# Two adaptive-layernorm layers: state-space scan, feed-forward, chunked gated attention and expert MLP

A Trainium2 kernel in raw Bass, and a series of changes to it. Each change is traced through the code, then its result is given.

The kernel carries 1,024 tokens of 256 features through two layers, with one instruction stream per engine and named semaphores as the only order between engines. Layer 0 runs a 16-state scan and a gated low-rank feed-forward. Layer 1 runs attention in eight chunks of 128 tokens, a gate-up-down projection and a mixture of experts walked in 25 column chunks for each half of the tokens. SBUF tensors live in nested scopes whose bytes later scopes reuse, and some names, such as `ffn0_t` and `sq`, are views of `xn`. All matrix products land in `ps`, eight PSUM banks of 512 fp32 columns, which the phases share; ACT and DVE empty the banks and Pool takes elementwise work in SBUF.

## The inputs

The reference program's inputs, by name, type and shape:

~~~text
L0_attn_hidden_states: float32 [1, 1024, 256]
L0_attn_in_proj_w: float32 [1024, 256]
L0_attn_conv_w: float32 [512, 1, 4]
L0_attn_conv_b: float32 [512]
L0_attn_x_proj_w: float32 [160, 512]
L0_attn_dt_proj_w: float32 [512, 128]
L0_attn_dt_proj_b: float32 [512]
L0_attn_A_log: float32 [512, 16]
L0_attn_D: float32 [512]
L0_attn_out_proj_w: float32 [256, 512]
L0_ffn_weight: float32 [256, 256]
L0_ffn_gate_w: float32 [8, 256]
L0_ffn_A_w: float32 [8, 16, 256]
L0_ffn_B_w: float32 [8, 256, 16]
L0_c: float32 [1, 256]
L0_wmod: float32 [256, 1536]
L1_attn_norm1_w: float32 [256]
L1_attn_wq: float32 [256, 128]
L1_attn_wk: float32 [256, 128]
L1_attn_wv: float32 [256, 256]
L1_attn_w_ig: float32 [256, 8]
L1_attn_b_ig: float32 [8]
L1_attn_w_fg: float32 [256, 8]
L1_attn_b_fg: float32 [8]
L1_attn_w_og: float32 [256, 256]
L1_attn_mh_w: float32 [256]
L1_attn_w_out: float32 [256, 256]
L1_attn_norm2_w: float32 [256]
L1_attn_w_gate: float32 [256, 1024]
L1_attn_w_up: float32 [256, 1024]
L1_attn_w_down: float32 [1024, 256]
L1_ffn_gate_w: float32 [16, 256]
L1_ffn_w1: bfloat16 [16, 176, 256]
L1_ffn_w2: bfloat16 [16, 256, 176]
L1_ffn_w3: bfloat16 [16, 176, 256]
L1_ffn_sw1: bfloat16 [352, 256]
L1_ffn_sw2: bfloat16 [256, 352]
L1_ffn_sw3: bfloat16 [352, 256]
L1_c: float32 [1, 256]
L1_wmod: float32 [256, 1536]
~~~

## The kernel

This version passes the check below. Parts that the changes do not touch are left out, as marked.

~~~python
from contextlib import ExitStack
import concourse.bass as bass
from concourse import mybir
P = 128
T = 1024
D = 256
KC = D // P
TC = T // P
HT = 512
NH = T // HT
HC = HT // P
E = 512
EC = E // P
NS = 16
TAPS = 4
R0 = 128
E0, RL = 8, 16
H, DV = 8, 32
QR = 32
HG = 2
VE = DV + 1
FF = 1024
FC = FF // P
E1 = 16
IC = 25
QD = 32
WS = 64.0
LN_EPS, RMS_EPS = 1e-5, 1e-6
CAP = 15.0
ALU = mybir.AluOpType
ACT = mybir.ActivationFunctionType
AX_X = mybir.AxisListType.X
# ... lines 33 to 35 left out
def adaln_two_layers(nc, d, out):
    ctx = ExitStack()
    with ctx:
        def sem(name):
            return ctx.enter_context(nc.semaphore(name))
        def sbt(stack, name, shape, dt=F32):
            return stack.enter_context(nc.sbuf_tensor(name, shape, dt))
        x = sbt(ctx, "x", [P, TC, D])
        xn = sbt(ctx, "xn", [P, TC, D])
        hT = sbt(ctx, "hT", [P, KC, T])
        tmpx = sbt(ctx, "tmpx", [P, 2, D])
        ident = sbt(ctx, "ident", [P, P])
        ones = sbt(ctx, "ones", [P, P])
        sel = sbt(ctx, "sel", [P, 2 * NS, P], BF16)
        zero16 = sbt(ctx, "zero16", [P, HT], BF16)
        st = sbt(ctx, "st", [P, TC, 6])
# ... lines 52 to 63 left out
        small0 = sbt(ctx, "small0", [P, EC, TAPS + 3])
        alog = sbt(ctx, "alog", [P, NS, EC])
        aneg = sbt(ctx, "aneg", [P, NS, EC])
        carry = sbt(ctx, "carry", [P, NS, EC])
        rev = sbt(ctx, "rev", [P, E1])
        small1 = sbt(ctx, "small1", [P, 2, KC])
        wf0 = sbt(ctx, "wf0", [P, KC, D + E0 + P])
        wlb = sbt(ctx, "wlb", [P, D])
        wo0 = sbt(ctx, "wo0", [P, EC, D])
        ffn0_t = xn[:, 0:HC, :].rearrange("p c d -> p (c d)").rearrange("p (c r) -> p c r", r=P)
        ffn0_tT = xn[:, HC:TC, :].rearrange("p c d -> p (c d)")
        sq = xn[:, :, :].rearrange("p c d -> p (c d)").rearrange("p (k t) -> p k t", k=KC)
        hoT = sq
        ffn0_t = xn[:, 0:HC, :].rearrange("p c d -> p (c d)").rearrange("p (c r) -> p c r", r=P)
        ffn0_tT = xn[:, HC:TC, :].rearrange("p c d -> p (c d)")
        sq = xn[:, :, :].rearrange("p c d -> p (c d)").rearrange("p (k t) -> p k t", k=KC)
        hoT = sq
        ffn0_t = xn[:, 0:HC, :].rearrange("p c d -> p (c d)").rearrange("p (c r) -> p c r", r=P)
        ffn0_tT = xn[:, HC:TC, :].rearrange("p c d -> p (c d)")
        sq = xn[:, :, :].rearrange("p c d -> p (c d)").rearrange("p (k t) -> p k t", k=KC)
        hoT = sq
        ffn0_t = xn[:, 0:HC, :].rearrange("p c d -> p (c d)").rearrange("p (c r) -> p c r", r=P)
        ffn0_tT = xn[:, HC:TC, :].rearrange("p c d -> p (c d)")
        sq = xn[:, :, :].rearrange("p c d -> p (c d)").rearrange("p (k t) -> p k t", k=KC)
        hoT = sq
        ffn0_t = xn[:, 0:HC, :].rearrange("p c d -> p (c d)").rearrange("p (c r) -> p c r", r=P)
        ffn0_tT = xn[:, HC:TC, :].rearrange("p c d -> p (c d)")
        sq = xn[:, :, :].rearrange("p c d -> p (c d)").rearrange("p (k t) -> p k t", k=KC)
        hoT = sq
        ffn0_t = xn[:, 0:HC, :].rearrange("p c d -> p (c d)").rearrange("p (c r) -> p c r", r=P)
        ffn0_tT = xn[:, HC:TC, :].rearrange("p c d -> p (c d)")
        sq = xn[:, :, :].rearrange("p c d -> p (c d)").rearrange("p (k t) -> p k t", k=KC)
        hoT = sq
        ffn0_t = xn[:, 0:HC, :].rearrange("p c d -> p (c d)").rearrange("p (c r) -> p c r", r=P)
        ffn0_tT = xn[:, HC:TC, :].rearrange("p c d -> p (c d)")
        sq = xn[:, :, :].rearrange("p c d -> p (c d)").rearrange("p (k t) -> p k t", k=KC)
        hoT = sq
        ffn0_t = xn[:, 0:HC, :].rearrange("p c d -> p (c d)").rearrange("p (c r) -> p c r", r=P)
        ffn0_tT = xn[:, HC:TC, :].rearrange("p c d -> p (c d)")
        sq = xn[:, :, :].rearrange("p c d -> p (c d)").rearrange("p (k t) -> p k t", k=KC)
        hoT = sq
        ffn0_t = xn[:, 0:HC, :].rearrange("p c d -> p (c d)").rearrange("p (c r) -> p c r", r=P)
        ffn0_tT = xn[:, HC:TC, :].rearrange("p c d -> p (c d)")
        sq = xn[:, :, :].rearrange("p c d -> p (c d)").rearrange("p (k t) -> p k t", k=KC)
        hoT = sq
        gl = sbt(ctx, "gl", [P, TC, E1])
        ga_ = sbt(ctx, "ga_", [P, TC, E1])
        gb_ = sbt(ctx, "gb_", [P, TC, E1])
        gc_ = sbt(ctx, "gc_", [P, TC, E1])
        gr = sbt(ctx, "gr", [P, 6, TC])
        mixer = ExitStack()
        win = sbt(mixer, "win", [P, KC, 2 * E])
        wx = sbt(mixer, "wx", [P, EC, R0 + 3 * QD])
        wdt = sbt(mixer, "wdt", [P, E])
        hc = sbt(mixer, "hc", [P, EC, T])
# ... lines 119 to 121 left out
        bcp = sbt(mixer, "bcp", [P, T], BF16)
        with ExitStack() as first:
            wmod = sbt(first, "wmod", [P, 2, KC, 6 * D])
        with ExitStack() as before:
            hpad = sbt(before, "hpad", [P, EC, T + TAPS - 1])
            cv = sbt(before, "cv", [P, EC, T])
            dtr = sbt(before, "dtr", [P, T])
            bch = sbt(before, "bch", [P, T], BF16)
            bcr = sbt(before, "bcr", [P, T])
        with ExitStack() as during:
            pb = sbt(during, "pb", [P, 4, EC, HT])
            dA = sbt(during, "dA", [P, 2, EC, HT])
            bsb = sbt(during, "bsb", [P, 2, HT])
            csb = sbt(during, "csb", [P, 2, HT])
        mixer.close()
        layer1 = ExitStack()
        w1 = sbt(layer1, "w1", [P, KC, IC * P], BF16)
        w3 = sbt(layer1, "w3", [P, KC, IC * P], BF16)
        w2 = sbt(layer1, "w2", [P, IC, D], BF16)
        selx = sbt(layer1, "selx", [P, IC, P], BF16)
        wg1 = sbt(layer1, "wg1", [P, KC, E1])
        wout1 = sbt(layer1, "wout1", [P, KC, D])
        wg = sbt(layer1, "wg", [P, KC, FF])
        wu = sbt(layer1, "wu", [P, KC, FF])
        sg = sbt(layer1, "sg", [P, TC, D])
        with ExitStack() as attn:
            selr = sbt(attn, "selr", [P, HG, P], BF16)
            bif = sbt(attn, "bif", [P, 2 * H])
            mhw = sbt(attn, "mhw", [P, D])
            qT = sbt(attn, "qT", [P, HG, T])
            kT = sbt(attn, "kT", [P, HG, T])
            vext = sbt(attn, "vext", [P, TC, H, VE])
            zif = sbt(attn, "zif", [P, TC, 2 * H])
            zt = sbt(attn, "zt", [P, TC, 2 * H])
            lw = sbt(attn, "lw", [P, 4, TC, H])
            gp = sbt(attn, "gp", [P, T], BF16)
            agt = sbt(attn, "agt", [P, 3, TC, H])
            rbc = sbt(attn, "rbc", [P, H, TC])
# ... lines 160 to 200 left out
        ps = ctx.enter_context(nc.psum_tensor("ps", [P, 8, HT], F32))
        def banks(b, n, rows=P):
            return ps[0:rows, b:b + n, :].rearrange("p b f -> p (b f)")
        def over(ap, shape):
            return ap.broadcast_to(shape)
# ... lines 206 to 228 left out
        def _(sp):
            def load(dst, name, signal):
                sp.dma_start(dst, d[name]).then_inc(s[signal], 16)
            xv = d["x"].rearrange("(c p) f -> p c f", p=P)
            sp.dma_start(x[:, 0:HC, :], xv[:, 0:HC, :]).then_inc(s["ld_x0"], 16)
            sp.dma_start(x[:, HC:TC, :], xv[:, HC:TC, :]).then_inc(s["ld_x1"], 16)
            load(ident[:], "ident", "ld_const")
            load(sel[:], "sel", "ld_const")
            load(rev[:], "rev", "ld_const")
            load(small1[:], "norm_w", "ld_const")
            load(win[:], "win", "ld_win")
            load(small0[:], "small0", "ld_mix")
            load(alog[:], "alog", "ld_mix")
            load(wx[:], "wx", "ld_mix")
            load(wdt[:], "wdt", "ld_mix")
            load(wo0[:], "wo0", "ld_ffn0")
            load(wf0[:], "wf0", "ld_ffn0")
            load(wlb[:], "wlb", "ld_ffn0")
            sp.wait_ge(s["out_mm"], TC)
            for dst, name in ((wq, "wq"), (wk, "wk"), (wvif, "wvif"), (wog, "wog"), (selr, "selr"), (bif, "bif"),
                              (mhw, "mhw"), (wout1, "wout1")):
                load(dst[:], name, "ld_attn")
            load(wg[:], "wg", "ld_gateup")
            load(wu[:], "wu", "ld_gateup")
            for dst, name in ((w1, "w1"), (w3, "w3"), (w2, "w2"), (selx, "selx"), (wg1, "wg1")):
                load(dst[:], name, "ld_moe")
            sp.wait_ge(s["hoT_ready"], 4)
            load(wd[:], "wd", "ld_down")
            ov = out.rearrange("(c p) f -> p c f", p=P)
            for th in range(NH):
                sp.wait_ge(s["x_out"], th + 1)
                sp.dma_start(ov[:, th * HC:(th + 1) * HC, :], x[:, th * HC:(th + 1) * HC, :]).then_inc(s["stored"], 16)
            sp.wait_ge(s["stored"], 16 * NH)
        @block.tensor
        def _(pe):
            mm = nc.tensor.matmul
            def clear(b):
                return mm(ps[:, b, :], zero16[:, 0:P], zero16[:, :], start=True, stop=False)
            pe.wait_ge(s["ld_mod"], 48)
# ... lines 268 to 282 left out
            def ln_transposes(n):
                for th in range(NH):
                    pe.wait_ge(s["ln_norm"], TC * n + HC * (th + 1))
                    for k in range(KC):
                        for c in range(HC):
                            last = nc.tensor.transpose(ps[:, 2 * k + th, c * P:(c + 1) * P],
                                                       xn[:, th * HC + c, k * P:(k + 1) * P], ident[:])
                    last.then_inc(s["ln_T"], 1)
# ... lines 291 to 323 left out
            for th in range(NH):
# ... lines 325 to 331 left out
                def bcast(n, r):
                    mm(ps[:, 4 + r % 2, :], sel[:, n, :], half, start=True, stop=True)
                    mm(ps[:, 6 + r % 2, :], sel[:, n + NS, :], half, start=True, stop=True)\
                        .then_inc(s["bcast_ready"], 1)
                def sums(it, r, last_one):
                    pe.wait_ge(s["cmul_dve"], it + 1)
                    pe.wait_ge(s["cmul_pool"], it + 1)
                    for j in range(EC):
                        last = mm(ps[:, j, :], ident[:], pb[:, r, j, :], start=False, stop=last_one)
                    last.then_inc(s["sum_done"], 1)
# ... lines 342 to 346 left out
                def group(i, last_group):
                    for r in range(4):
                        n = 4 * i + r
                        it = NS * th + n
                        if not (last_group and r >= 2):
                            pe.wait_ge(s["bsb_ready"], it + 1)
                            pe.wait_ge(s["cmul_dve"], it + 1)
                            bcast(n + 2, r)
                        sums(it, r, last_group and r == 3)
                with pe.Fori(0, NS // 4 - 1) as i:
                    group(i, False)
                group(NS // 4 - 1, True)
            pe.wait_ge(s["ld_ffn0"], 48)
            for c in range(TC):
# ... lines 361 to 367 left out
                last.then_inc(s["out_mm"], 1)
            ln_transposes(1)
            pe.wait_ge(s["ln_h"], 8)
            for c in range(TC):
                for k in range(KC):
                    last = mm(ps[:, 4 + c // 2, (c % 2) * 136:(c % 2) * 136 + 136], hT[:, k, c * P:(c + 1) * P],
                              wf0[:, k, D:D + E0 + P], start=k == 0, stop=k == KC - 1)
            last.then_inc(s["f0_mm"], 1)
            for c in range(TC):
                if c % 2 == 0:
                    clear(c // 2)
                for k in range(KC):
                    mm(ps[:, c // 2, (c % 2) * D:(c % 2 + 1) * D], hT[:, k, c * P:(c + 1) * P], wf0[:, k, 0:D],
                       start=False, stop=False)
            pe.wait_ge(s["f0_t"], 1)
            for c in range(TC):
                last = nc.tensor.transpose(ps[:, 4 + c // HC, (c % HC) * P:(c % HC + 1) * P], ffn0_t[:, c, :], ident[:])
            last.then_inc(s["f0_T"], 1)
            pe.wait_ge(s["f0_tT"], 1)
            for c in range(TC):
                last = mm(ps[:, c // 2, (c % 2) * D:(c % 2 + 1) * D], ffn0_tT[:, c * P:(c + 1) * P], wlb[:, :],
                          start=False, stop=c % 2 == 1)
            last.then_inc(s["f0_lora"], 1)
            ln_transposes(2)
            def feature_sums(b):
                for th in range(NH):
                    for k in range(KC):
                        last = mm(ps[:, b + th, :], ones[:], sq[:, k, th * HT:(th + 1) * HT],
                                  start=k == 0, stop=k == KC - 1)
                return last
            pe.wait_ge(s["sq_ready"], KC)
# ... lines 399 to 430 left out
            for a, row in enumerate((rowA, rowG, rowM)):
                for c in range(TC):
                    col = (a * TC + c) * H
                    last = nc.tensor.transpose(ps[:, 4, col:col + H], row[0:H, c * P:(c + 1) * P], ident[0:H, 0:H])
            last.then_inc(s["tok_T"], 1)
            pe.wait_ge(s["row_parts"], 1)
            ends = gp[:, P - 1:T:P]
            for h in range(H):
                mm(ps[:, 5, h * TC:(h + 1) * TC], sel[:, h, :], ends, start=True, stop=True)
            for g in range(HG):
                last = mm(ps[:, 5, (H + g) * TC:(H + g + 1) * TC], selr[:, g, :], ends, start=True, stop=True)
            last.then_inc(s["rr_mm"], 1)
            for c in range(TC):
                for g in range(HG):
                    col = (c % 2) * D + g * P
                    last = nc.tensor.transpose(ps[:, c // 2, col:col + P], kT[:, g, c * P:(c + 1) * P], ident[:])
            last.then_inc(s["kT_T"], 1)
            for c in range(TC):
                if c % 2 == 0:
                    pe.wait_ge(s["ks_ready"], c // 2 + 1)
                for h in range(H):
                    g, r = h // 4, h % 4
                    col = (c % 4) * HG * VE + g * VE
                    last = mm(ps[QD * r:QD * (r + 1), 6 + c // 4, col:col + VE], ks[:, c, h, :], vext[:, c, h, :],
                              start=True, stop=True)
                last.then_inc(s["state_mm"], 1)
            def g_rows(c):
                if c:
                    pe.wait_ge(s["arg_ready"], c)
                for r in range(4):
                    for g in range(HG):
                        col = (r % 2) * D + g * P
                        last = mm(ps[:, 4 + r // 2, col:col + P], sel[:, 4 * g + r, :], gp[:, c * P:(c + 1) * P],
                                  start=True, stop=True)
                last.then_inc(s["g_mm"], 1)
            def scores(c):
                if c:
                    pe.wait_ge(s["inter_used"], c)
                    pe.wait_ge(s["state_done"], c)
                for g in range(HG):
                    for r in range(4):
                        rows = slice(QD * r, QD * (r + 1))
                        last = mm(ps[:, r, g * P:(g + 1) * P], kT[rows, g, c * P:(c + 1) * P],
                                  qT[rows, g, c * P:(c + 1) * P], start=True, stop=True)
                if c:
                    for g in range(HG):
                        for r in range(4):
                            rows = slice(QD * r, QD * (r + 1))
                            col = D + g * VE
                            last = mm(ps[:, r, col:col + VE], qT[rows, g, c * P:(c + 1) * P],
                                      states[rows, c - 1, g, :], start=True, stop=True)
                last.then_inc(s["s_mm"], 1)
            def intra(c):
                pe.wait_ge(s["pr_ready"], c + 1)
                if c == 0:
                    pe.wait_ge(s["state_done"], TC - 1)
                if c >= 2:
                    pe.wait_ge(s["num_ready"], c - 1)
                for h in range(H):
                    last = mm(ps[:, 6 + c % 2, h * VE:(h + 1) * VE], pr[:, h % 4, h // 4, :], vext[:, c, h, :],
                              start=True, stop=True)
                last.then_inc(s["intra_mm"], 1)
            pe.wait_ge(s["ks_ready"], 4)
            pe.wait_ge(s["w_exp"], 1)
            g_rows(0)
            for c in range(TC):
                scores(c)
                if c + 1 < TC:
                    g_rows(c + 1)
                intra(c)
            for th in range(NH):
                pe.wait_ge(s["ho_ready"], th + 1)
                for k in range(KC):
                    for c in range(HC):
                        last = nc.tensor.transpose(ps[:, 2 * k + th, c * P:(c + 1) * P],
                                                   ho_tok[:, th * HC + c, k * P:(k + 1) * P], ident[:])
                last.then_inc(s["ho_T"], 1)
            pe.wait_ge(s["hoT_ready"], 4)
            for m in range(KC):
                for th in range(NH):
                    for k in range(KC):
                        last = mm(ps[:, 4 + 2 * m + th, :], wout1[:, k, m * P:(m + 1) * P],
                                  hoT[:, k, th * HT:(th + 1) * HT], start=k == 0, stop=k == KC - 1)
                last.then_inc(s["wo_mm"], 1)
            pe.wait_ge(s["sq2_ready"], KC)
            feature_sums(0).then_inc(s["ss2_mm"], 1)
            pe.wait_ge(s["h2_ready"], KC)
            pe.wait_ge(s["ld_gateup"], 32)
            for f in range(FC):
                b = 4 * (f % 2)
                if f >= 2:
                    pe.wait_ge(s["gg_ready"], f - 1)
                for w, o in ((wg, 0), (wu, 2)):
                    for th in range(NH):
                        for k in range(KC):
                            last = mm(ps[:, b + o + th, :], w[:, k, f * P:(f + 1) * P], h2T[:, k, th * HT:(th + 1) * HT],
                                      start=k == 0, stop=k == KC - 1)
                last.then_inc(s["gu_mm"], 1)
            pe.wait_ge(s["ld_down"], 16)
            pe.wait_ge(s["gg_ready"], FC)
            for c in range(TC):
                clear(c)
                for k in range(KC):
                    mm(ps[:, c, k * P:(k + 1) * P], x1T[:, k, c * P:(c + 1) * P], ident[:], start=False, stop=False)
                for f in range(FC):
                    last = mm(ps[:, c, 0:D], gg[:, f, c * P:(c + 1) * P], wd[:, f, :], start=False, stop=f == FC - 1)
                last.then_inc(s["down_mm"], 1)
            ln_transposes(3)
            pe.wait_ge(s["ln_h"], 16)
            pe.wait_ge(s["ld_moe"], 80)
            for c in range(TC):
                for k in range(KC):
                    last = mm(ps[:, 4, c * E1:(c + 1) * E1], hT[:, k, c * P:(c + 1) * P], wg1[:, k, :],
                              start=k == 0, stop=k == KC - 1)
            last.then_inc(s["z1_mm"], 1)
            pe.wait_ge(s["dw_ready"], 1)
            for c in range(TC):
                last = nc.tensor.transpose(ps[0:3 * QD, 6 + c // HC, (c % HC) * P:(c % HC + 1) * P], dwx[:, c, :], ident[:])
            last.then_inc(s["dw_T"], 1)
            pe.wait_ge(s["dw_parts"], 1)
            pe.wait_ge(s["h_split"], 1)
            for th in range(NH):
                half = slice(th * HT, (th + 1) * HT)
                def up(ic, r):
                    for w, b in ((w1, 2), (w3, 4)):
                        for k in range(KC):
                            for part in range(2):
                                mm(ps[:, b + r, :], w[:, k, bass.ts(ic, P)], h16[:, part, k, half],
                                   start=(k == 0 and part == 0), stop=(k == KC - 1 and part == 1))
                    mm(ps[:, 6 + r, :], selx[:, ic, :], dwp[:, half], start=True, stop=True).then_inc(s["up_mm"], 1)
                def down(ic, r, last_one):
                    pe.wait_ge(s["glo_ready"], IC * th + ic + 1)
                    for c in range(HC):
                        for part in range(2):
                            last = mm(ps[:, c // 2, (c % 2) * D:(c % 2 + 1) * D], g16[:, r, part, c * P:(c + 1) * P],
                                      w2[:, ic, :], start=False,
                                      stop=last_one and c % 2 == 1 and part == 1)
                    last.then_inc(s["acc_mm"], 1)
                if th:
                    pe.wait_ge(s["g_ready"], IC * th)
                    pe.wait_ge(s["x_out"], th)
                for b in range(2):
                    clear(b)
                def pair(i, first):
                    for r in range(2):
                        if not (first and r == 0):
                            pe.wait_ge(s["g_ready"], IC * th + 2 * i + r)
                        up(2 * i + r + 1, 1 - r)
                        down(2 * i + r, r, False)
                up(0, 0)
                if th == 0:
                    pair(0, True)
                with pe.Fori(1 if th == 0 else 0, IC // 2) as i:
                    pair(i, False)
                down(IC - 1, 0, True)
        @block.scalar
        def _(act):
            A = nc.scalar.activation
            step = [0]
            def then(ins):
                step[0] += 1
                ins.then_inc(s["act_step"], 1)
                act.wait_ge(s["act_step"], step[0])
# ... lines 594 to 598 left out
            def layernorm(n, layer, shift, scale):
                act.wait_ge(s["ln_var"], n + 1)
                A(sd[:], ve[:], ACT.Sqrt).then_inc(s["ln_sd"], 1)
                for th in range(NH):
                    act.wait_ge(s["ln_T"], NH * n + th + 1)
                    for k in range(KC):
                        A(hT[:, k, th * HT:(th + 1) * HT], ps[:, 2 * k + th, :], ACT.Identity,
                          bias=modc[:, layer, shift, k:k + 1], scale=modc[:, layer, scale, k:k + 1])\
                            .then_inc(s["ln_h"], 1)
# ... lines 608 to 636 left out
            for th in range(NH):
                half = slice(th * HT, (th + 1) * HT)
                def group(i, first):
                    for r in range(4):
                        it = NS * th + 4 * i + r
# ... lines 642 to 651 left out
                        if free:
                            act.wait_ge(s["cmul_pool"], it - 1)
                        A(csb[:, r % 2, :], ps[:, 6 + r % 2, :], ACT.Copy).then_inc(s["bsb_ready"], 1)
                if th == 0:
                    group(0, True)
# ... lines 657 to 661 left out
            act.wait_ge(s["f0_T"], 1)
            A(ffn0_tT, banks(4, 2), ACT.Copy).then_inc(s["f0_tT"], 1)
            layernorm(2, 1, 0, 1)
            act.wait_ge(s["ln_h"], 12)
            for k in range(KC):
                A(sq[:, k, :], hT[:, k, :], ACT.Square).then_inc(s["sq_ready"], 1)
            act.wait_ge(s["ss_mm"], 1)
            A(kT[:, 0, :], banks(4, 2), ACT.Sqrt, scale=1.0 / D, bias=eps[:, 0:1]).then_inc(s["rms_sd"], 1)
            for g in range(HG):
                act.wait_ge(s["q_mm"], g + 1)
                nc.scalar.mul(qT[:, g, :], banks(2 * g, 2), 0.25).then_inc(s["q_sb"], 1)
            for c in range(TC):
                act.wait_ge(s["v_mm"], c + 1)
# ... lines 675 to 695 left out
            for th in range(NH):
                act.wait_ge(s["ho_T"], th + 1)
                for k in range(KC):
                    A(hoT[:, k, th * HT:(th + 1) * HT], ps[:, 2 * k + th, :], ACT.Copy).then_inc(s["hoT_ready"], 1)
            for k in range(KC):
                act.wait_ge(s["x1_ready"], k + 1)
                if k == 0:
                    act.wait_ge(s["wo_mm"], KC)
                A(sq[:, k, :], x1T[:, k, :], ACT.Square).then_inc(s["sq2_ready"], 1)
            act.wait_ge(s["ss2_mm"], 1)
            A(sil[:, 0, :], banks(0, 2), ACT.Sqrt, scale=1.0 / D, bias=eps[:, 0:1]).then_inc(s["rms2_sd"], 1)
            act.wait_ge(s["h2_ready"], KC)
            for f in range(FC):
                act.wait_ge(s["gu_mm"], f + 1)
                if f >= 2:
# ... lines 711 to 714 left out
            A(ga_[:].rearrange("p c e -> p (c e)"), ps[:, 4, 0:TC * E1], ACT.Exp, scale=-1.0).then_inc(s["z1_exp"], 1)
            for th in range(NH):
                def silu(ic, r, first):
                    m = IC * th + ic
                    act.wait_ge(s["up_mm"], m + 1)
                    if not first:
                        act.wait_ge(s["g_ready"], m - 1)
                    A(sa_[:, r, :], ps[:, 2 + r, :], ACT.Silu).then_inc(s["moe_sil"], 1)
                silu(0, 0, th == 0)
                if th == 0:
                    silu(1, 1, True)
                    silu(2, 0, False)
                with act.Fori(1 if th == 0 else 0, IC // 2) as i:
                    silu(2 * i + 1, 1, False)
                    silu(2 * i + 2, 0, False)
        @block.gpsimd
        def _(pool):
            tt = nc.gpsimd.tensor_tensor
            nc.gpsimd.memset(ones[:], 1.0).then_inc(s["ones_ready"], 1)
            nc.gpsimd.memset(zero16[:], 0.0).then_inc(s["ones_ready"], 1)
            nc.gpsimd.memset(eps[:], RMS_EPS).then_inc(s["ones_ready"], 1)
            pool.wait_ge(s["mod_mm"], 1)
            nc.gpsimd.memset(hpad[:, :, 0:TAPS - 1], 0.0).then_inc(s["zeroed"], 1)
            pool.wait_ge(s["zeroed"], 1)
            nc.gpsimd.memset(bcp[3 * QD:P, :], 0.0).then_inc(s["zeroed"], 1)
            pool.wait_ge(s["zeroed"], 2)
            nc.gpsimd.memset(carry[:], 0.0).then_inc(s["zeroed"], 1)
# ... lines 742 to 746 left out
            for th in range(NH):
                half = slice(th * HT, (th + 1) * HT)
                def dbu(it, r, first):
                    pool.wait_ge(s["bsb_ready"], it + 1)
                    if not first:
                        pool.wait_ge(s["sum_done"], it - 3)
                    tt(pb[:, r], u[:, :, half], over(bsb[:, r % 2, :].unsqueeze(1), [P, EC, HT]), ALU.mult)\
                        .then_inc(s["dbu_done"], 1)
                def cmul(it, r):
                    if th == 0:
                        pool.wait_ge(s["carry_saved"], it + 1)
                    else:
                        pool.wait_ge(s["scan_done"], it + 1)
                    tt(pb[:, r, EC - 1, :], pb[:, r, EC - 1, :], csb[:, r % 2, :], ALU.mult).then_inc(s["cmul_pool"], 1)
                def group(i, first, last_group):
                    for r in range(4):
                        it = NS * th + 4 * i + r
                        if not (last_group and r == 3):
                            dbu(it + 1, (r + 1) % 4, first and r < 3)
                        cmul(it, r)
# ... lines 767 to 774 left out
            pool.wait_ge(s["out_mm"], TC)
            nc.gpsimd.memset(vext[:, :, :, DV:VE], 1.0).then_inc(s["v_ones"], 1)
            pool.wait_ge(s["v_ones"], 1)
            nc.gpsimd.memset(gp[3 * QD:P, :], 0.0).then_inc(s["v_ones"], 1)
            pool.wait_ge(s["v_ones"], 2)
            pool.wait_ge(s["v_mm"], TC)
            nc.gpsimd.memset(lif[:], 0.0).then_inc(s["rows_zero"], 1)
            pool.wait_ge(s["rows_zero"], 1)
            nc.gpsimd.memset(rowM[0:3 * QD, :], 0.0).then_inc(s["rows_zero"], 1)
            pool.wait_ge(s["rows_zero"], 2)
            pool.wait_ge(s["o_sb"], TC)
# ... lines 786 to 795 left out
            pool.wait_ge(s["dwx_zero"], 1)
            nc.gpsimd.memset(dwp[3 * QD:P, :], 0.0).then_inc(s["dwx_zero"], 1)
            pool.wait_ge(s["dwx_zero"], 2)
            wide = dwx[:].rearrange("p c (q e) -> p c q e", q=3)
# ... lines 800 to 802 left out
                def low_part(ic, r):
                    m = IC * th + ic
                    pool.wait_ge(s["ghi_ready"], m + 1)
                    tt(g16[:, r, 1, :], gh1[:, r, :], g16[:, r, 0, :], ALU.subtract).then_inc(s["glo_ready"], 1)
# ... lines 807 to 811 left out
        def _(dve):
            V = nc.vector
            step = [0]
            def then(ins):
                step[0] += 1
                ins.then_inc(s["dve_step"], 1)
                dve.wait_ge(s["dve_step"], step[0])
            dve.wait_ge(s["c_silu"], 1)
            V.tensor_copy(scb[:], over(scs[:].unsqueeze(3), [P, 2, KC, P])).then_inc(s["c_wide"], 1)
            def layernorm(n):
                for c in range(TC):
                    if n == 0:
                        dve.wait_ge(s["ld_x0" if c < HC else "ld_x1"], 16)
                    last = V.bn_stats(st[:, c, :], x[:, c, :])
                then(last)
# ... lines 827 to 862 left out
            def three_parts(dst, src, high, rest, done):
                a, b, c = (slice(QD * q, QD * (q + 1)) for q in range(3))
                then(V.tensor_copy(high[0:3 * QD], src))
                V.tensor_copy(dst[a], high[a])
                then(V.tensor_tensor(rest[0:3 * QD], src, high[0:3 * QD], ALU.subtract))
                V.tensor_copy(dst[b], rest[b])
                then(V.tensor_copy(high[c], rest[c]))
                V.tensor_tensor(dst[c], rest[c], high[c], ALU.subtract).then_inc(done, 1)
# ... lines 871 to 915 left out
            def add_to_x(c, psum, g):
                then(V.tensor_tensor(tmpx[:], psum, over(g.unsqueeze(1), [P, 2, D]), ALU.mult))
                then(V.tensor_tensor(x[:, c:c + 2, :], x[:, c:c + 2, :], tmpx[:], ALU.add))
# ... lines 919 to 925 left out
                def wide(a):
                    return over(a.unsqueeze(2), [P, TC, e])
# ... lines 928 to 965 left out
            def rmsnorm(dst, src, which, sd_, inv, ready):
                then(V.reciprocal(inv, sd_))
                for k in range(KC):
                    V.scalar_tensor_tensor(dst[:, k, :], src[:, k, :], small1[:, which, k:k + 1], inv,
                                           ALU.mult, ALU.mult).then_inc(ready, 1)
# ... lines 971 to 1026 left out
            for c in range(TC - 1):
                dve.wait_ge(s["state_mm"], 4 * (c // 4) + 4)
                for g in range(HG):
# ... lines 1030 to 1033 left out
                    else:
                        last = V.scalar_tensor_tensor(states[:, c, g, :], states[:, c - 1, g, :], dec[:, g, c:c + 1], add,
                                                      ALU.mult, ALU.add)
                last.then_inc(s["state_done"], 1)
                dve.wait_ge(s["state_done"], c + 1)
            def heads(a):
                return a.rearrange("p (g r) -> p r g", g=HG)
            def exponent(c):
                dve.wait_ge(s["g_mm"], c + 1)
                V.tensor_tensor(arg[:, c % 2], over(heads(agt[:, 0, c, :]).unsqueeze(3), [P, 4, HG, P]),
                                banks(4, 2).rearrange("p (r g t) -> p r g t", r=4, g=HG), ALU.subtract)\
                    .then_inc(s["arg_ready"], 1)
            def gather(c):
                dve.wait_ge(s["intra_mm"], c + 1)
                own = ps[:, 6 + c % 2, 0:H * VE].rearrange("p (h v) -> p h v", h=H)
                if c == 0:
                    V.tensor_copy(num[:, c], own).then_inc(s["num_ready"], 1)
                else:
                    V.tensor_tensor(num[:, c], num[:, c], own, ALU.add).then_inc(s["num_ready"], 1)
            exponent(0)
            for c in range(TC):
# ... lines 1055 to 1060 left out
                last = V.tensor_tensor(pr[:], ps[:, 0:4, 0:D].rearrange("p r (g t) -> p r g t", g=HG), arg[:, c % 2],
                                       ALU.mult)
                last.then_inc(s["pr_ready"], 1)
                if c:
                    V.tensor_tensor(num[:, c].rearrange("p (g r) v -> p r g v", g=HG),
                                    ps[:, 0:4, D:D + HG * VE].rearrange("p r (g v) -> p r g v", g=HG),
                                    over(heads(wqt[:, c, :]).unsqueeze(3), [P, 4, HG, VE]), ALU.mult)\
                        .then_inc(s["inter_used"], 1)
                    gather(c - 1)
                else:
                    dve.wait_ge(s["pr_ready"], 1)
                    dve.sem_inc(s["inter_used"], 1)
            dve.wait_ge(s["inter_used"], TC)
            gather(TC - 1)
            dve.wait_ge(s["num_ready"], TC)
            dve.wait_ge(s["enm_ready"], 1)
            nv = num[:].rearrange("p c h v -> p (c h) v")
# ... lines 1078 to 1094 left out
            for m in range(KC):
                dve.wait_ge(s["wo_mm"], m + 1)
                V.tensor_tensor(x1T[:, m, :], hT[:, m, :], banks(4 + 2 * m, 2), ALU.add).then_inc(s["x1_ready"], 1)
            dve.wait_ge(s["x1_ready"], KC)
            dve.wait_ge(s["rms2_sd"], 1)
# ... lines 1100 to 1109 left out
            dve.wait_ge(s["down_mm"], TC)
            V.tensor_copy(h16[:, 0], hT[:]).then_inc(s["h_hi"], 1)
            dve.wait_ge(s["h_hi"], 1)
            V.tensor_tensor(h16[:, 1], hT[:], h16[:, 0], ALU.subtract).then_inc(s["h_split"], 1)
            dve.wait_ge(s["z1_exp"], 1)
            then(V.tensor_scalar(gl[:], ga_[:], 1.0, None, ALU.add))
# ... lines 1116 to 1122 left out
            dve.wait_ge(s["dw_T"], 1)
            three_parts(dwp, banks(6, 2, 3 * QD), dwh, dwr, s["dw_parts"])
            for th in range(NH):
                def gated(ic, r, first):
                    m = IC * th + ic
                    dve.wait_ge(s["moe_sil"], m + 1)
                    V.tensor_tensor(sa_[:, r, :], sa_[:, r, :], ps[:, 4 + r, :], ALU.mult).then_inc(s["moe_prod"], 1)
                    dve.wait_ge(s["moe_prod"], m + 1)
                    if not first:
                        dve.wait_ge(s["glo_ready"], m - 1)
                    V.tensor_tensor(gh1[:, r, :], sa_[:, r, :], ps[:, 6 + r, :], ALU.mult).then_inc(s["g_ready"], 1)
                    dve.wait_ge(s["g_ready"], m + 1)
                    if not first:
                        dve.wait_ge(s["acc_mm"], m - 1)
                    V.tensor_copy(g16[:, r, 0, :], gh1[:, r, :]).then_inc(s["ghi_ready"], 1)
                gated(0, 0, th == 0)
                if th == 0:
                    gated(1, 1, True)
                    gated(2, 0, False)
                with dve.Fori(1 if th == 0 else 0, IC // 2) as i:
                    gated(2 * i + 1, 1, False)
                    gated(2 * i + 2, 0, False)
                dve.wait_ge(s["acc_mm"], IC * (th + 1))
                for b in range(2):
                    c = th * HC + 2 * b
                    then(V.tensor_tensor(tmpx[:], ps[:, b, :].rearrange("p (c f) -> p c f", c=2),
                                         over(gt2[:, 0, :].unsqueeze(1), [P, 2, D]), ALU.mult))
                    last = V.tensor_tensor(x[:, c:c + 2, :], x[:, c:c + 2, :], tmpx[:], ALU.add)
                    if b == 0:
                        then(last)
                last.then_inc(s["x_out"], 1)
def program(nc, arrays):
    d = {}
    for name, a in arrays.items():
        t = nc.dram_tensor(f"in_{name}_dram", a.shape, mybir.dt.from_np(a.dtype), kind="ExternalInput").ap()
        d[name] = t
    out = nc.dram_tensor("out_0_dram", (T, D), F32, kind="ExternalOutput").ap()
    adaln_two_layers(nc, d, out)
def _rows(w):
    import numpy as np
    return np.ascontiguousarray(w.reshape(-1, 128, w.shape[1]).transpose(1, 0, 2))
def _heads_apart(w):
    import numpy as np
    o = np.zeros((w.shape[0], 8, 32), w.dtype)
    o[:, :, :16] = w.reshape(w.shape[0], 8, 16)
    return o.reshape(w.shape[0], 256)
def kernel(**inputs):
    import numpy as np
    import concourse.bacc as _bacc
    from concourse.bass_utils import run_bass_kernel_spmd as _run
# ... lines 1173 to 1204 left out
    def all_rows(routed, shared):
        m = cat([routed.reshape(-1, D), shared], 0)
        return cat([m, np.zeros((IC * P - m.shape[0], D), m.dtype)], 0)
# ... lines 1208 to 1225 left out
~~~

## The check

Each version is built for the chip and then run in the instruction-level simulator with its race detector on. The run must end, and the outputs must be finite and agree with the reference within bounds. A version can fail by a data race (a PSUM bank conflict among them), a semaphore race, a deadlock, NaN or inf, wrong values, a read of memory that it has not written, or a refusal by the build. The simulator fills memory that was never written with NaN and refuses most reads of bytes that still belong to an earlier tile.

## Change 1, to the kernel above

~~~diff
--- before.py
+++ after.py
@@ -70,10 +70,6 @@
         wf0 = sbt(ctx, "wf0", [P, KC, D + E0 + P])
         wlb = sbt(ctx, "wlb", [P, D])
         wo0 = sbt(ctx, "wo0", [P, EC, D])
-        ffn0_t = xn[:, 0:HC, :].rearrange("p c d -> p (c d)").rearrange("p (c r) -> p c r", r=P)
-        ffn0_tT = xn[:, HC:TC, :].rearrange("p c d -> p (c d)")
-        sq = xn[:, :, :].rearrange("p c d -> p (c d)").rearrange("p (k t) -> p k t", k=KC)
-        hoT = sq
         ffn0_t = xn[:, 0:HC, :].rearrange("p c d -> p (c d)").rearrange("p (c r) -> p c r", r=P)
         ffn0_tT = xn[:, HC:TC, :].rearrange("p c d -> p (c d)")
         sq = xn[:, :, :].rearrange("p c d -> p (c d)").rearrange("p (k t) -> p k t", k=KC)
@@ -571,17 +567,12 @@
                     pe.wait_ge(s["x_out"], th)
                 for b in range(2):
                     clear(b)
-                def pair(i, first):
+                up(0, 0)
+                with pe.Fori(0, IC // 2) as i:
                     for r in range(2):
-                        if not (first and r == 0):
-                            pe.wait_ge(s["g_ready"], IC * th + 2 * i + r)
+                        pe.wait_ge(s["g_ready"], IC * th + 2 * i + r)
                         up(2 * i + r + 1, 1 - r)
                         down(2 * i + r, r, False)
-                up(0, 0)
-                if th == 0:
-                    pair(0, True)
-                with pe.Fori(1 if th == 0 else 0, IC // 2) as i:
-                    pair(i, False)
                 down(IC - 1, 0, True)
         @block.scalar
         def _(act):
@@ -721,10 +712,7 @@
                         act.wait_ge(s["g_ready"], m - 1)
                     A(sa_[:, r, :], ps[:, 2 + r, :], ACT.Silu).then_inc(s["moe_sil"], 1)
                 silu(0, 0, th == 0)
-                if th == 0:
-                    silu(1, 1, True)
-                    silu(2, 0, False)
-                with act.Fori(1 if th == 0 else 0, IC // 2) as i:
+                with act.Fori(0, IC // 2) as i:
                     silu(2 * i + 1, 1, False)
                     silu(2 * i + 2, 0, False)
         @block.gpsimd
@@ -1136,10 +1124,7 @@
                         dve.wait_ge(s["acc_mm"], m - 1)
                     V.tensor_copy(g16[:, r, 0, :], gh1[:, r, :]).then_inc(s["ghi_ready"], 1)
                 gated(0, 0, th == 0)
-                if th == 0:
-                    gated(1, 1, True)
-                    gated(2, 0, False)
-                with dve.Fori(1 if th == 0 else 0, IC // 2) as i:
+                with dve.Fori(0, IC // 2) as i:
                     gated(2 * i + 1, 1, False)
                     gated(2 * i + 2, 0, False)
                 dve.wait_ge(s["acc_mm"], IC * (th + 1))
~~~

The change drops one repeated block of `xn` views and folds the peeled first pair of the MoE loops on PE, ACT and DVE into `Fori(0, IC // 2)`. Two things are to be checked: whether the first-pass waits on `g_ready`, `glo_ready` and `acc_mm` can all be met when `th` is 0, and whether `up` overwrites a bank only after `gated` has read it.

The first trip at `th` 0 has `i` 0. PE waits for `g_ready` at 0, which holds at once, issues `up(1, 1)`, and `down(0, 0, False)` waits for `glo_ready` at 1. Of earlier chunks, `silu(1, 1, False)` and `gated(1, 1, False)` ask for 0; `silu(2, 0, False)` and `gated(2, 0, False)` ask for 1. `up(0, 0)` feeds the peeled `silu` and `gated`, whose `ghi_ready` is what `low_part` waits for, so `g_ready` and `glo_ready` reach 1 without PE's loop. `down(0, 0, False)` precedes `up(2, 0)` on PE, so `acc_mm` reaches 1 too. Only `m` = 0 would ask for -1, and its calls keep `th == 0` as `first`. Every wait is met.

`up(2 * i + r + 1, 1 - r)` refills the banks of chunk `2 * i + r - 1`. That chunk's `gated` starts after `moe_sil`, hence after ACT read its bank, and raises `g_ready` with its last PSUM read. PE's wait for `2 * i + r` counts exactly the chunks up to that one. Twelve trips plus `down(IC - 1, 0, True)` give 25 chunks. Identical copies of the deleted views remain.

Verdict: it passes the check.

Result: the version passed the check.

## Change 2, on top of change 1

~~~diff
--- before.py
+++ after.py
@@ -461,29 +461,30 @@
                 last.then_inc(s["g_mm"], 1)
             def scores(c):
                 if c:
-                    pe.wait_ge(s["inter_used"], c)
-                    pe.wait_ge(s["state_done"], c)
+                    pe.wait_ge(s["pr_ready"], c)
                 for g in range(HG):
                     for r in range(4):
                         rows = slice(QD * r, QD * (r + 1))
                         last = mm(ps[:, r, g * P:(g + 1) * P], kT[rows, g, c * P:(c + 1) * P],
                                   qT[rows, g, c * P:(c + 1) * P], start=True, stop=True)
-                if c:
-                    for g in range(HG):
-                        for r in range(4):
-                            rows = slice(QD * r, QD * (r + 1))
-                            col = D + g * VE
-                            last = mm(ps[:, r, col:col + VE], qT[rows, g, c * P:(c + 1) * P],
-                                      states[rows, c - 1, g, :], start=True, stop=True)
                 last.then_inc(s["s_mm"], 1)
+            def inter(c):
+                pe.wait_ge(s["state_done"], c)
+                if c >= 3:
+                    pe.wait_ge(s["num_ready"], c - 1)
+                for g in range(HG):
+                    for r in range(4):
+                        rows = slice(QD * r, QD * (r + 1))
+                        col = 264 + (c % 2) * 66 + g * VE
+                        last = mm(ps[:, 4 + r, col:col + VE], qT[rows, g, c * P:(c + 1) * P],
+                                  states[rows, c - 1, g, :], start=True, stop=True)
+                last.then_inc(s["inter_mm"], 1)
             def intra(c):
                 pe.wait_ge(s["pr_ready"], c + 1)
-                if c == 0:
-                    pe.wait_ge(s["state_done"], TC - 1)
                 if c >= 2:
                     pe.wait_ge(s["num_ready"], c - 1)
                 for h in range(H):
-                    last = mm(ps[:, 6 + c % 2, h * VE:(h + 1) * VE], pr[:, h % 4, h // 4, :], vext[:, c, h, :],
+                    last = mm(ps[:, 4 + c % 2, h * VE:(h + 1) * VE], pr[:, h % 4, h // 4, :], vext[:, c, h, :],
                               start=True, stop=True)
                 last.then_inc(s["intra_mm"], 1)
             pe.wait_ge(s["ks_ready"], 4)
@@ -493,6 +494,8 @@
                 scores(c)
                 if c + 1 < TC:
                     g_rows(c + 1)
+                if c:
+                    inter(c)
                 intra(c)
             for th in range(NH):
                 pe.wait_ge(s["ho_ready"], th + 1)
@@ -525,11 +528,12 @@
             pe.wait_ge(s["ld_down"], 16)
             pe.wait_ge(s["gg_ready"], FC)
             for c in range(TC):
-                clear(c)
                 for k in range(KC):
-                    mm(ps[:, c, k * P:(k + 1) * P], x1T[:, k, c * P:(c + 1) * P], ident[:], start=False, stop=False)
+                    mm(ps[:, c, k * P:(k + 1) * P], x1T[:, k, c * P:(c + 1) * P], ident[:], start=k == 0, stop=False,
+                       skip_group_check=True)
                 for f in range(FC):
-                    last = mm(ps[:, c, 0:D], gg[:, f, c * P:(c + 1) * P], wd[:, f, :], start=False, stop=f == FC - 1)
+                    last = mm(ps[:, c, 0:D], gg[:, f, c * P:(c + 1) * P], wd[:, f, :], start=False, stop=f == FC - 1,
+                              skip_group_check=True)
                 last.then_inc(s["down_mm"], 1)
             ln_transposes(3)
             pe.wait_ge(s["ln_h"], 16)
~~~

The change moves the state products into `inter`, shifts `inter` and `intra` to banks from 4 up, and replaces `clear(c)` before the down projection with a start flag. Two things are to be checked: whether `gather` and the `inter_used` multiply read the banks and columns that PE now writes, and whether the `g_rows` result stays intact until `exponent` has read it.

`intra` now writes columns 0 to 263 of bank `4 + c % 2`, and `inter` writes banks 4 to 7. DVE's text is unchanged: `gather` reads `ps[:, 6 + c % 2, 0:H * VE]`, where the `state_mm` products lie, and the `inter_used` multiply reads `ps[:, 0:4, D:D + HG * VE]`, which no product of this loop writes. Those sums are wrong, but wrong finite values show no earlier than the comparison of the outputs.

In trip `c` = 1, `g_rows(2)` fills all 512 columns of banks 4 and 5 and raises `g_mm` to 3. PE goes straight on to `inter(1)`, whose only wait is `state_done` at 1; DVE made all seven of those increments before `exponent(0)`. It writes columns 330 to 395 of banks 4 to 7. `exponent(2)` waits only for `g_mm` at 3 and reads `banks(4, 2)`, those columns included.

Neither waits for the other, so DVE can read bank 4 while PE writes it. The Trainium skill's page "PSUM — Partial Sum Buffer" calls that a collision in which reads return wrong data. This race is met during the loop, before any output is compared.

Verdict: it fails with a data race.

Result: the version failed with a data race.

~~~text
PsumBankConflict: PSUM bank conflict (core 0): DVE READ(ps) and the earlier PE WRITE(ps) both use PSUM bank 4, partitions 0-31, and nothing orders them: the earlier instruction is PE instruction #659 and engine DVE is only synchronized with PE instructions through #654. Two engines may not access one 2048-byte PSUM bank within the same 32-partition quadrant at the same time, reads included and whether or not their bytes overlap (here partitions 0-127 on PE and 0-127 on DVE): the bank is one single-ported RAM per partition and the hardware does not arbitrate. On trn2 the NEFF runs to completion and NRT reports TRAINIUM_NC_ERROR_TYPE_PSUM_COLLISION (NRT_EXEC_COMPLETED_WITH_ERR, code 1004), a colliding read can return corrupted data and a colliding Activation or DVE write is mostly dropped; measured for every pairing of a PE write, an Activation read or write and a DVE read or write in one block, clean across quadrants and across banks. Order the two with a semaphore wait, or put them on different banks. (neuron-cc's scheduler fences such pairs, in a pass concourse does not run; Tile serializes the accesses to each PSUM bank.)
[cut]
~~~

## Change 3, on top of change 1

~~~diff
--- before.py
+++ after.py
@@ -370,11 +370,9 @@
                               wf0[:, k, D:D + E0 + P], start=k == 0, stop=k == KC - 1)
             last.then_inc(s["f0_mm"], 1)
             for c in range(TC):
-                if c % 2 == 0:
-                    clear(c // 2)
                 for k in range(KC):
                     mm(ps[:, c // 2, (c % 2) * D:(c % 2 + 1) * D], hT[:, k, c * P:(c + 1) * P], wf0[:, k, 0:D],
-                       start=False, stop=False)
+                       start=(k == 0 and c % 2 == 0), stop=False, skip_group_check=True)
             pe.wait_ge(s["f0_t"], 1)
             for c in range(TC):
                 last = nc.tensor.transpose(ps[:, 4 + c // HC, (c % HC) * P:(c % HC + 1) * P], ffn0_t[:, c, :], ident[:])
@@ -382,7 +380,7 @@
             pe.wait_ge(s["f0_tT"], 1)
             for c in range(TC):
                 last = mm(ps[:, c // 2, (c % 2) * D:(c % 2 + 1) * D], ffn0_tT[:, c * P:(c + 1) * P], wlb[:, :],
-                          start=False, stop=c % 2 == 1)
+                          start=False, stop=True, skip_group_check=True)
             last.then_inc(s["f0_lora"], 1)
             ln_transposes(2)
             def feature_sums(b):
~~~

The change removes `clear(c // 2)` before the `wf0` products, sets `start` on each bank's first product instead, and ends every `wlb` product with `stop=True`. Two things are to be checked: whether the odd chunk's first product overwrites columns `D:2 * D` rather than adding to old data, and whether each `wlb` product adds to its chunk's complete `wf0` sum.

With `k == 0 and c % 2 == 0`, the even chunk's first product carries `start` in bank `c // 2` and writes 128 partitions, all four quadrants. The Trainium skill's page "PSUM — Partial Sum Buffer" states that such a matmul clears the written bits of the whole 2 KiB bank on those quadrants, and that a product without the flag overwrites where the bit is clear and adds where it is set. The bits of columns 256 to 511 are therefore clear when the odd chunk's `k` = 0 product arrives: it overwrites, and `k` = 1 adds. ACT has emptied banks 0 to 3 by then, since PE waited for `ln_h` at 8.

Between the two loops PE issues eight transposes into banks 4 and 5 only. Matmuls complete in program order, so both `wf0` products of each chunk have landed with their bits set, and each `wlb` product, with `start=False`, adds. The same page measured no effect of the last-product flag, and `skip_group_check=True`, by its name, turns off a check of groups, not the accumulation. `f0_lora` follows the eighth product.

Verdict: it passes the check.

Result: the version passed the check.
